# A change to a kernel

A Trainium2 kernel in raw Bass. Each change is traced through the code before it is run; then its result is given, and at the end why.

## The inputs

From the reference program:

~~~python
kernel_name = 'mk_seq_preln_d2_jaxref_r4_501be4'
~~~

The reference program's inputs, by name, type and shape:

~~~text
L0_attn_x: float32 [16, 512, 256]
L0_attn_u_w: float32 [256, 768]
L0_attn_u_b: float32 [768]
L0_attn_v_w: float32 [256, 768]
L0_attn_v_b: float32 [768]
L0_attn_o_w: float32 [768, 256]
L0_attn_o_b: float32 [256]
L0_attn_pos_w: float32 [1, 128]
L0_attn_pos_b: float32 [128]
L0_attn_lw0: float32 [128, 128]
L0_attn_lb0: float32 [128]
L0_attn_lw1: float32 [128, 128]
L0_attn_lb1: float32 [128]
L0_attn_lw2: float32 [128, 128]
L0_attn_lb2: float32 [128]
L0_attn_out_w: float32 [128, 768]
L0_attn_out_b: float32 [768]
L0_ffn_router_w: float32 [256, 16]
L0_ffn_wg_r: float32 [16, 256, 64]
L0_ffn_wu_r: float32 [16, 256, 64]
L0_ffn_wd_r: float32 [16, 64, 256]
L0_ffn_wg_s: float32 [2, 256, 128]
L0_ffn_wu_s: float32 [2, 256, 128]
L0_ffn_wd_s: float32 [2, 128, 256]
L1_attn_W_in: float32 [256, 1024]
L1_attn_conv_w: float32 [512, 4]
L1_attn_conv_b: float32 [512]
L1_attn_W_x: float32 [512, 96]
L1_attn_W_dt: float32 [64, 512]
L1_attn_b_dt: float32 [512]
L1_attn_A_log: float32 [512, 16]
L1_attn_D: float32 [512]
L1_attn_W_out: float32 [512, 256]
L1_ffn_W1: float32 [8, 512, 256]
L1_ffn_b1: float32 [8, 512]
L1_ffn_W2: float32 [8, 256, 512]
L1_ffn_b2: float32 [8, 256]
L1_ffn_Wg: float32 [8, 256]
L1_ffn_bg: float32 [8]
~~~

## The kernel

This version passes the check below. Parts that the changes do not touch are left out, as marked.

~~~python
from contextlib import ExitStack
import numpy as np
import concourse.bass as bass
from concourse import mybir
FP32 = mybir.dt.float32
BF16 = mybir.dt.bfloat16
F32R = mybir.dt.float32r
U32 = mybir.dt.uint32
ALU = mybir.AluOpType
ACT = mybir.ActivationFunctionType
AX = mybir.AxisListType
P = 128
B, L, E = 16, 512, 256
NT = L // P
KE = E // P
LN_EPS = 1e-5
R = 128
D1 = 768
NCG = D1 // P
SRMS_EPS = 1e-8
PAD = P - 1
ROW = PAD + L + 1
NJ = NT * B
# ... lines 24 to 27 left out
W1 = KE * H1 * P
W2 = H1 * E
W_ROW = W1 + W2 + H1 + E
TOKENS = B * L
SLOT = 2 * P
ROOM = TOKENS + SLOT
SLOTS = 2 * TOKENS // SLOT + E1 - 1
CT = 4
RING_T = 4
RING_C = 2
# ... lines 38 to 169 stand in the diff
    with ctx:
        def sb(name, shape, dt=FP32):
            return ctx.enter_context(nc.sbuf_tensor(name, shape, dt))
        def sem(name):
            spent.append(ctx.enter_context(nc.semaphore(name)))
            return spent[-1]
        ident = sb("t_ident", [P, P])
        half = sb("t_half", [P, NT])
        xnT = sb("t_xnT", [P, KE, B * L])
# ... lines 179 to 191 stand in the diff
        u_w = sb("t_u_w", [P, 2, KE, P])
        u_b = sb("t_u_b", [P, 2])
        u_act = sb("t_u_act", [P, 2, NT, P])
        conv = sb("t_conv", [P, 2, NT, P])
        gated = sb("t_gated", [P, 2, NT, P])
        zero = sb("t_zero", [1, L], BF16)
# ... lines 198 to 207 stand in the diff
        rstd_done = sem("t_rstd_done")
        xn_done = sem("t_xn_done")
        xnT_done = sem("t_xnT_done")
        xnT_out = sem("t_xnT_out")
        v_done = sem("t_v_done")
        v_biased = sem("t_v_biased")
        v_out = sem("t_v_out")
        T_used = sem("t_T_used")
        conv_out = sem("t_conv_out")
        stored = [sem(f"t_stored{r}") for r in range(RING_C)]
# ... lines 218 to 223 left out
        w_in = [sem(f"t_w_in{r}") for r in range(2)]
# ... lines 225 to 227 left out
        passed = sem("t_passed")
        block = ctx.enter_context(nc.Block())
        x_v = x_dram.rearrange("b (i p) e -> b p i e", p=P)
        LOADS = P // CT
        PER = CB // CT
        def groups(engine, group):
            group(0, 0, 1, False, True)
            with engine.Fori(0, NCG // 2 - 1) as pair:
                group(2 * pair + 1, 1, pair + 2, True, True)
                group(2 * pair + 2, 0, pair + 2, True, True)
# ... lines 238 to 250 left out
        @block.sync
        def _(sp):
            sp.dma_start(ident[:, :], c["ident"]).then_inc(const_in, 16)
            def load_weights(g, r):
                sp.dma_start(v_w[:, r, :, :], c["v_w"][bass.ds(g, 1), :, :, :].rearrange("o p k n -> p (o k) n"))\
                    .then_inc(w_in[r], 16)
                sp.dma_start(v_b[:, r, :], c["v_b"][bass.ds(g, 1), :].partition_broadcast(P)
                             .rearrange("p o n -> p (o n)")).then_inc(w_in[r], 16)
            def load_tiles(g, n):
                src = bass.AP(pad_dram.tensor, g * (P * ROW) + n * CT * ROW, [[1, PQ], [ROW, CT], [1, L + SHIFT]])
                loaded = slice(0, PQ) if n % 2 == 0 else slice(SHIFT, P)
                sp.dma_start(T[loaded, n % RING_T, :, :], src).then_inc(T_in[n % RING_T], 16)
            def store(g, m):
                sp.dma_start(conv_dram[bass.ds(g, 1), m, :, :, :].rearrange("o q p t -> p (o q) t"),
                             result[:, m % RING_C, :, :]).then_inc(stored[m % RING_C], 16)
            def load_gate_weights(g, r):
                sp.dma_start(u_w[:, r, :, :], c["u_w"][bass.ds(g, 1), :, :, :].rearrange("o p k n -> p (o k) n"))\
                    .then_inc(u_in[r], 16)
                sp.dma_start(u_b[:, r:r + 1], c["u_b"][bass.ds(g, 1), :, :].rearrange("o p n -> p (o n)")).then_inc(u_in[r], 16)
            def load_conv(g, b):
                sp.wait_ge(gated_done, g * B + max(b - 1, 0) + 1)
                sp.sem_inc(passed, 1)
                src = bass.AP(conv_dram.tensor, g * (P * NJ * P) + b * P, [[NJ * P, P], [B * P, NT], [1, P]])
                sp.dma_start(conv[:, b % 2, :, :], src).then_inc(conv_in[b % 2], 16)
            def store_gated(g, b):
                sp.wait_ge(gated_done, g * B + b + 2)
# ... lines 277 to 294 stand in the diff
                if m == 0:
                    for r in range(RING_C):
                        sp.wait_ge(stored[r], 16 * (g + 1) * (NM // RING_C) + 1)
                load_conv(g, m)
                if m:
                    store_gated(g, m - 1)
            def group(g, r, loads, before, after):
                if after:
# ... lines 303 to 322 left out
            groups(sp, group)
            for m in range(NM):
                gate(NCG - 1, m)
            store_gated(NCG - 1, B - 1)
            for r in range(2):
                sp.wait_ge(gated_stored[r], 16 * NCG * B // 2 + 1)
        @block.gpsimd
        def _(pool):
# ... lines 331 to 368 stand in the diff
                psum = v_bank[b % 2][:, :].rearrange("p (i n) -> p i n", n=P)
                nc.vector.tensor_tensor(v_sum[:, b % 2, :, :], psum,
                                        v_b[:, r, :].unsqueeze(1).to_broadcast([P, NT, P]), ALU.add)\
                    .then_inc(v_biased, 1)
            def widen(g, n):
                dve.wait_ge(T_in[n % RING_T], loads_of(g, n))
                nc.vector.tensor_copy(*second_quarter(n)).then_inc(T_half[1], 1)
            def fill(g, n):
# ... lines 377 to 387 stand in the diff
                dve.wait_ge(gated_stored[b % 2], 16 * (g * (B // 2) + b // 2) + 1)
                nc.vector.tensor_tensor(gated[:, b % 2, :, :], u_act[:, b % 2, :, :], conv[:, b % 2, ::-1, :],
                                        ALU.mult).then_inc(gated_done, 1)
            def group(g, r, loads, before, after):
                if after:
                    dve.wait_ge(w_in[1 - r], 32 * loads)
                for b in range(B):
                    ahead = PER * (b + 1)
                    if ahead < LOADS or after:
                        widen(g + ahead // LOADS, ahead % LOADS + 1)
                        fill(g + ahead // LOADS, ahead % LOADS)
                    if after:
                        add_bias(g + 1, 1 - r, b)
                    if before:
                        gate(g - 1, b)
            groups(dve, group)
            for b in range(B):
# ... lines 405 to 417 stand in the diff
                nc.scalar.activation(dst, v_sum[:, b % 2, :, :], ACT.Silu).then_inc(v_out, 1)
            def widen(g, n):
                act.wait_ge(T_in[n % RING_T], loads_of(g, n))
                nc.scalar.copy(*second_quarter(n)).then_inc(T_half[0], 1)
            def fill(g, n):
# ... lines 423 to 432 stand in the diff
                nc.scalar.activation(u_act[:, b % 2, :, ::-1], u_bank[b % 2][:, :].rearrange("p (i t) -> p i t", t=P),
                                     ACT.Silu, bias=u_b[:, r:r + 1]).then_inc(u_out, 1)
            def group(g, r, loads, before, after):
                if before:
                    act.wait_ge(u_in[1 - r], 32 * (loads - 1))
                if after:
                    act.wait_ge(T_used, g * LOADS + 1)
                for m in range(NM):
# ... lines 441 to 444 left out
                    if after:
                        activate(g + 1, 1 - r, m)
                    act.wait_ge(T_used, g * LOADS + PER * (m + 1) + 1)
                    if m >= RING_C:
                        act.wait_ge(stored[m % RING_C], 16 * (g * (NM // RING_C) + m // RING_C) + 1)
                    else:
                        act.wait_ge(stored[m % RING_C], 16 * (g * (NM // RING_C)) + 1)
                    nc.scalar.copy(result[:, m % RING_C, :, :].rearrange("p q t -> p (q t)"),
                                   conv_bank[m % NV][:, :]).then_inc(conv_out, 1)
                    if before:
                        gate(g - 1, 1 - r, m)
            groups(act, group)
            act.wait_ge(u_in[1], 16 * NCG)
            for b in range(B):
                gate(NCG - 1, 1, b)
# ... lines 460 to 475 stand in the diff
                    for k in range(KE):
                        last = nc.tensor.matmul(v_bank[b % 2][:, i * P:(i + 1) * P],
                                                xnT[:, k, b * L + i * P:b * L + (i + 1) * P], v_w[:, r, k, :],
# ... lines 479 to 486 stand in the diff
                m = n // PER
                if n % PER == 0:
                    nc.tensor.matmul(conv_bank[m % NV][:, :], zero[:, 0:P], zero[:, :], start=True, stop=False)
                at_t = n % 2 * SHIFT
                for lags in ((3, 2), (1, 0)):
                    for lag in lags:
                        for q in range(CT):
                            chan = n * CT + q
                            side, at = chan % 2 * NJ, chan % CB // 2 * P
                            last = nc.tensor.matmul(conv_bank[m % NV][side:side + NJ - lag * B, at:at + P],
                                                    V[r][:, chan, lag * B:NJ],
                                                    T[:, n % RING_T, q, at_t + lag * P:at_t + (lag + 1) * P],
                                                    start=False,
                                                    stop=(lag == 0 and chan % CB >= CB - 2))
                last.then_inc(T_used, 1)
            def gate(g, r, b):
                pe.wait_ge(u_out, g * B + max(b - 1, 0) + 1)
                for k in range(KE):
                    last = nc.tensor.matmul(u_bank[b % 2][:, :], u_w[:, r, k, :], xnT[:, k, b * L:(b + 1) * L],
                                            start=(k == 0), stop=(k == KE - 1))
                last.then_inc(u_done, 1)
            def group(g, r, loads, before, after):
                pe.wait_ge(v_out, (g + 1) * B + 1)
                if after:
                    pe.wait_ge(w_in[1 - r], 32 * loads)
# ... lines 512 to 522 left out
            pe.wait_ge(u_in[1], 16 * NCG)
# ... lines 524 to 531 left out
N = 16
# ... lines 533 to 537 left out
HALF = NB // 2
RING_A = 2
class Products:
    def __init__(self, sem, name, banks, order, ahead=0):
# ... lines 542 to 545 left out
        for i, key in enumerate(order):
            bank = i % len(banks)
# ... lines 548 to 555 left out
    def before(self, seq, *key):
        _, bank, nth = self.place[key]
# ... lines 558 to 564 left out
        self.engine, self.sem, self.per_seq, self.seq, self.n = engine, sem, per_seq, seq, 0
# ... lines 566 to 572 left out
def mixtures_and_scan(nc, c, x_dram, gated_dram, x3_dram, xn_dram, token_dram, table_dram, b_dram, filled, spent):
    ctx = ExitStack()
    with ctx:
        def sb(name, shape, dt=FP32):
            return ctx.enter_context(nc.sbuf_tensor(name, shape, dt))
        def sem(name):
            return ctx.enter_context(nc.semaphore(name))
        ident = sb("ident", [P, P])
        half = sb("half", [P, NT])
# ... lines 582 to 601 left out
        before = sb("before", [P, P], BF16)
# ... lines 603 to 605 left out
        def norm_buffers(name, x, xn, xT):
# ... lines 607 to 615 left out
            n.stat_done = sem(f"{name}_stat")
            n.var_done = sem(f"{name}_var")
            n.eps_added = sem(f"{name}_eps")
            n.rstd_done = sem(f"{name}_rstd_done")
            n.scaled = sem(f"{name}_scaled")
            n.offset_done = sem(f"{name}_offset_done")
            n.xn_done = sem(f"{name}_xn")
# ... lines 623 to 680 left out
        bank = [ctx.enter_context(nc.psum_tensor(f"bank{i}", [P, L], FP32)) for i in range(8)]
        pt = Products(sem, "pt", bank[0:4],
# ... lines 683 to 695 left out
        ph = Products(sem, "ph", bank[4:6],
# ... lines 697 to 699 left out
        loaded = sem("loaded")
# ... lines 701 to 711 left out
        passed = sem("passed")
        x_in = sem("x_in")
# ... lines 714 to 745 left out
        block = ctx.enter_context(nc.Block())
# ... lines 747 to 773 left out
        def _(sp):
            for dst, src in first_consts:
                sp.dma_start(dst, src).then_inc(entered, 16)
            def load_x(seq):
                sp.sem_inc(passed, 1)
                sp.dma_start(f0_x[:, :, :], x_dram[bass.ds(seq, 1), :, :].rearrange("o (i p) e -> p (o i) e", p=P))\
                    .then_inc(x_in, 16)
# ... lines 781 to 886 left out
        def _(pool):
# ... lines 888 to 896 left out
            def rstd(n, seq):
# ... lines 898 to 911 left out
            def softplus_low(seq, pair):
                pool.wait_ge(soft_lin, seq * NB + 2 * pair + 2)
                part = slice(2 * pair, 2 * pair + 2)
                nc.gpsimd.tensor_tensor(low, low, xc[:, part, :], ALU.mult).then_inc(soft_low, 1)
            def input_scale(seq, r, q, first):
# ... lines 917 to 920 left out
                part = slice(q * HALF, (q + 1) * HALF)
                nc.gpsimd.tensor_tensor(dtx[:, part, :], m_dt[r][:, part, :], m_xs[r][:, part, :], ALU.mult)\
                    .then_inc(dtx_done, 1)
            def inputs(seq, n, q, first):
# ... lines 925 to 930 left out
                part = slice(q * HALF, (q + 1) * HALF)
# ... lines 932 to 941 left out
            def gate(seq, r, q):
# ... lines 943 to 946 left out
                part = slice(q * HALF, (q + 1) * HALF)
# ... lines 948 to 986 left out
            def statistics(n, seq):
                for i in range(NT):
                    nc.vector.bn_stats(n.stats[:, i, :], n.x[:, i, :]).then_inc(n.stat_done, 1)
                dve.wait_ge(n.stat_done, (seq + 1) * NT)
                dve.sem_inc(passed, 1)
                for i in range(NT):
                    nc.vector.bn_aggr(n.moments[:, i, :], n.stats[:, i, :]).then_inc(n.var_done, 1)
# ... lines 994 to 1286 left out
            def normalise(n, seq):
                act.wait_ge(n.offset_done, seq + 1)
                act.wait_ge(n.rstd_done, seq + 1)
                for i in range(NT):
                    nc.scalar.activation(n.xn[:, i, :], n.x[:, i, :], ACT.Identity, bias=n.offset[:, i:i + 1],
                                         scale=n.rstd[:, i:i + 1]).then_inc(n.xn_done, 1)
# ... lines 1293 to 1460 left out
        def _(pe):
# ... lines 1462 to 1473 left out
            def product(t, key, out, pairs):
                pe.wait_ge(pt.free(*key), pt.before(t, *key))
                for k, (weights, moving) in enumerate(pairs):
                    last = nc.tensor.matmul(out, weights, moving, start=(k == 0), stop=(k == len(pairs) - 1))
                last.then_inc(pt.ready, 1)
            def logits(n, t, name, which, weights, experts):
# ... lines 1480 to 1482 left out
                for i in range(NT):
                    for k in range(KE):
                        last = nc.tensor.matmul(pt.psum("logits", which)[:, i * experts:(i + 1) * experts],
# ... lines 1486 to 1488 left out
            def transpose_comb(t):
                pe.wait_ge(r0.comb_done, t + 1)
                pe.wait_ge(pt.free("combT"), pt.before(t, "combT"))
                for i in range(NT):
                    comb = r0.comb[:, i, :, :].rearrange("p a n -> p (a n)")
                    last = nc.tensor.matmul(pt.psum("combT")[0:comb.shape[1], i * P:(i + 1) * P], comb,
                                            ident[:, :], start=True, stop=True)
                last.then_inc(pt.ready, 1)
            def outputs(t, k):
# ... lines 1498 to 1500 left out
                for i in (2 * k, 2 * k + 1):
# ... lines 1502 to 1504 left out
                    last = nc.tensor.matmul(out, one_row[:, :], o_b[:, :], start=False, stop=True)
# ... lines 1506 to 1533 left out
            def weights_C(t):
# ... lines 1535 to 1537 left out
                for i in range(NT):
                    last = nc.tensor.transpose(pt.psum("CT")[:, i * 2 * N:(i + 1) * 2 * N],
# ... lines 1540 to 1548 left out
            def leave(t, r, k):
                pe.wait_ge(y_done, 2 * (t - 2))
                pe.wait_ge(pt.free("out", k), pt.before(t, "out", k))
                for i in (2 * k, 2 * k + 1):
                    for j in range(NB):
                        last = nc.tensor.matmul(pt.psum("out", k)[:, i % 2 * E:(i % 2 + 1) * E],
# ... lines 1555 to 1564 left out
            def state(seq, n, i):
                pe.wait_ge(scanned, (seq * N + n + 1) * NB)
                pe.wait_ge(ph.free("h", n, i), ph.before(seq, "h", n, i))
                for j in range(NB):
                    last = nc.tensor.transpose(ph.psum("h", n, i)[:, j * P:(j + 1) * P],
                                               m_h[n % 2][:, j, i * P:(i + 1) * P], ident[:, :])
                last.then_inc(ph.ready, 1)
            def turn_back(seq, j):
# ... lines 1573 to 1576 left out
                for i in range(NT):
                    last = nc.tensor.transpose(ph.psum("y", j)[:, i * P:(i + 1) * P],
# ... lines 1579 to 1686 left out
RING_W = 5
# ... lines 1688 to 1690 left out
LEVELS = TOKENS // SLOT
def experts(nc, c, xn_dram, token_dram, table_dram, filled, out_dram):
    ctx = ExitStack()
    with ctx:
        def sb(name, shape, dt=FP32):
            return ctx.enter_context(nc.sbuf_tensor(name, shape, dt))
        def sem(name):
            return ctx.enter_context(nc.semaphore(name))
        ident = sb("e_ident", [P, P])
        room = sb("e_room", [P, E1])
        steps = sb("e_steps", [P, LEVELS])
# ... lines 1702 to 1713 left out
        last = sb("e_last", [P, 1])
# ... lines 1715 to 1738 left out
        bank = [ctx.enter_context(nc.psum_tensor(f"e_bank{i}", [P, 2, SLOT], FP32)) for i in range(8)]
        xT_bank, z_bank, y_bank = bank[0:2], bank[2:6], bank[6:8]
        turned_bank = y_bank[0]
        loaded = sem("e_loaded")
        step = sem("e_step")
# ... lines 1744 to 1747 left out
        passed = sem("e_passed")
        w_in = [sem(f"e_w_in{r}") for r in range(RING_W)]
# ... lines 1750 to 1757 left out
        summed = sem("e_summed")
        block = ctx.enter_context(nc.Block())
# ... lines 1760 to 1774 left out
        def _(sp):
            for dst, src in consts:
                sp.dma_start(dst, src).then_inc(loaded, 16)
        @block.gpsimd
        def _(pool):
            pool.wait_ge(tables, 2)
            nc.gpsimd.indirect_dma_start(
                out=tokens[:, :, :].rearrange("p n o -> p (n o)"), out_offset=None,
                in_=token_dram.rearrange("(r n) o -> r (n o)", n=SLOT),
                in_offset=bass.IndirectOffsetOnAxis(ap=block_row[:, 0:1], axis=0)).then_inc(tokens_in, 16)
            def fetch_weights(t):
                r = t % RING_W
                if t >= RING_W:
                    pool.wait_ge(summed, t - RING_W + 1)
                nc.gpsimd.indirect_dma_start(
                    out=w[:, r, :], out_offset=None, in_=table_dram,
                    in_offset=bass.IndirectOffsetOnAxis(ap=w_row[:, t:t + 1], axis=0)).then_inc(w_in[r], 16)
            def fetch_rows(t):
# ... lines 1793 to 1795 left out
                for a in range(2):
                    nc.gpsimd.indirect_dma_start(
                        out=xg[:, r, a, :], out_offset=None, in_=xn_dram.rearrange("b t e -> (b t) e"),
                        in_offset=bass.IndirectOffsetOnAxis(ap=x_row[:, a, t:t + 1], axis=0)).then_inc(xg_in[r], 16)
            def add_rows(t):
# ... lines 1801 to 1804 left out
                for a in range(2):
                    nc.gpsimd.indirect_dma_start(
# ... lines 1807 to 1809 left out
                        bounds_check=TOKENS - 1, oob_is_err=False, compute_op=ALU.add).then_inc(y_added, 16)
# ... lines 1811 to 1826 left out
        def _(dve):
            done = [0]
            def mark(instruction):
                instruction.then_inc(step, 1)
                done[0] += 1
            def settled():
                dve.wait_ge(step, done[0])
            dve.wait_ge(loaded, 16 * len(consts))
# ... lines 1835 to 1860 left out
            shape = [P, SLOTS, E1 - 1]
# ... lines 1862 to 1887 left out
            for t in range(SLOTS):
                dve.wait_ge(y_done, t + 1)
                dve.wait_ge(w_in[t % RING_W], 16 * (t // RING_W + 1))
                if t >= 2:
                    dve.wait_ge(y_out, 2 * (t - 1))
                nc.vector.tensor_tensor(y_sum[:, t % 2, :, :], y_bank[t % 2][:, :, :],
                                        b2_of(t).unsqueeze(1).to_broadcast([P, 2, E]), ALU.add).then_inc(summed, 1)
                dve.wait_ge(summed, t + 1)
                if t >= RING_Y:
                    dve.wait_ge(y_added, added(t - RING_Y))
                for a in range(2):
                    nc.vector.tensor_scalar(y[:, t % RING_Y, a, :], y_sum[:, t % 2, a, :], weight[:, a, t:t + 1],
                                            None, ALU.mult).then_inc(y_out, 1)
        @block.scalar
        def _(act):
            def copy_xT(t):
                act.wait_ge(xT_done, t + 1)
                if t >= 2:
                    act.wait_ge(z_done, H1 * (t - 1))
                nc.scalar.copy(xT[:, t % 2, :, :], xT_bank[t % 2][:, :, :]).then_inc(xT_out, 1)
            copy_xT(0)
            copy_xT(1)
            for t in range(SLOTS):
                for j in range(H1):
                    act.wait_ge(z_done, H1 * t + j // 2 * 2 + 2)
                    act.wait_ge(w_in[t % RING_W], 16 * (t // RING_W + 1))
                    if t >= 2:
                        act.wait_ge(y_done, t - 1)
                    nc.scalar.activation(h[:, t % 2, j, :], z_bank[t % 2 * 2 + j // 2][:, j % 2, :], ACT.Relu,
                                         bias=b1_of(t, j)).then_inc(h_out, 1)
                if t + 2 < SLOTS:
                    copy_xT(t + 2)
        @block.tensor
        def _(pe):
            def turn_x(t):
                pe.wait_ge(xg_in[t % RING_X], 32 * (t // RING_X + 1))
                if t >= 2:
                    pe.wait_ge(xT_out, t - 1)
                for k in range(KE):
                    for a in range(2):
                        last_one = nc.tensor.transpose(xT_bank[t % 2][:, k, a * P:(a + 1) * P],
                                                       xg[:, t % RING_X, a, k * P:(k + 1) * P], ident[:, :])
                last_one.then_inc(xT_done, 1)
            def first_layer(t):
                pe.wait_ge(xT_out, t + 1)
                pe.wait_ge(w_in[t % RING_W], 16 * (t // RING_W + 1))
                for j in range(H1):
                    if t >= 2:
                        pe.wait_ge(h_out, H1 * (t - 2) + j // 2 * 2 + 2)
                    for k in range(KE):
                        last_one = nc.tensor.matmul(z_bank[t % 2 * 2 + j // 2][:, j % 2, :], w1_of(t, k, j),
                                                    xT[:, t % 2, k, :], start=(k == 0), stop=(k == KE - 1))
                    last_one.then_inc(z_done, 1)
            def second_layer(t):
                if t >= 2:
                    pe.wait_ge(summed, t - 1)
# ... lines 1944 to 1951 left out
            pe.wait_ge(loaded, 16 * len(consts))
            pe.wait_ge(tokens_in, 16)
            for a in range(2):
                for w_or_id in range(2):
                    turned = nc.tensor.transpose(turned_bank[:, a, w_or_id * P:(w_or_id + 1) * P],
                                                 tokens[:, a * P:(a + 1) * P, w_or_id], ident[:, :])
            turned.then_inc(tokens_turned, 1)
            turn_x(0)
            turn_x(1)
            first_layer(0)
            for t in range(SLOTS):
                if t + 2 < SLOTS:
                    turn_x(t + 2)
                if t + 1 < SLOTS:
                    first_layer(t + 1)
                second_layer(t)
STEPS_F0, STEPS_M, STEPS_F1 = 20, 10, 24
# ... lines 1969 to 1977 stand in the diff
    table = nc.dram_tensor("table", (E1 * P, W_ROW), FP32, kind="Internal").ap()
    with ExitStack() as ctx:
        filled = ctx.enter_context(nc.sbuf_tensor("filled", [P, E1], FP32))
        mixtures_and_scan(nc, a, a["x"], gated, out, xn, token, table, b_rows, filled, spent)
        experts(nc, a, xn, token, table, filled, out)
def arrays_of(w):
    def f(name):
        return np.asarray(w[name])
    def rows(m):
        return np.ascontiguousarray(m.reshape(-1, P, m.shape[-1]).transpose(1, 0, 2))
    def columns(v):
        return np.ascontiguousarray(v.reshape(-1, P).T)
    def grouped(m):
        return np.ascontiguousarray(m.reshape(-1, P, m.shape[1] // P, P).transpose(2, 1, 0, 3))
    a = {
        "x": f("L0_attn_x"),
        "x_back": np.ascontiguousarray(f("L0_attn_x").reshape(B, NT, P, E)[:, :, ::-1]).reshape(B, L, E),
        "ident": np.eye(P, dtype=np.float32),
        "positions": columns(np.arange(L, dtype=np.float32)),
        "decay": np.power(np.float32(0.99), np.arange(L, dtype=np.float32)).astype(np.float32),
        "pos_w": f("L0_attn_pos_w")[0], "pos_b": f("L0_attn_pos_b"),
        "layer_w": np.stack([f(f"L0_attn_lw{i}") for i in range(3)], axis=1),
        "layer_b": np.stack([f(f"L0_attn_lb{i}") for i in range(3)]),
        "out_w": f("L0_attn_out_w"), "out_b": columns(f("L0_attn_out_b")),
# ... lines 2002 to 2044 left out
~~~

## The check

Each version is built for the chip and then run in the instruction-level simulator with its race detector on. The run must end, and the outputs must be finite and agree with the reference within bounds. A version can fail by a data race, a semaphore race, a deadlock, NaN or inf, wrong values, a read of memory that it has not written, or a refusal by the build. The simulator fills memory that was never written with NaN and refuses most reads of bytes that still belong to an earlier tile. The race detector takes semaphore waits and drains, with what follows from them, as order. Queue order serves between TensorE's matmuls and transposes, except in the row-tile case below; on another engine it does not order a compute instruction's write after an earlier compute instruction's read, whatever the distance. It also counts as data races, when nothing orders them, two engines on one PSUM bank and 32-partition quadrant, reads included; two matmuls from different row tiles of one tiling mode into one bank and quadrant; and two Pool instructions in which different Q7 cores both read or both write the same 16 partitions, the cores being counted from each operand's start partition. A wait on an engine's compute instruction covers its earlier compute instructions. Most reads of SBUF or PSUM bytes last written under another tensor's name are refused, padding included.

## Change 1, to the kernel above

~~~diff
--- before.py
+++ after.py
@@ -38,132 +38,6 @@
 PH = P // 2
 PQ = P // 4
 SHIFT = P - PQ
-def position_coefficients(nc, c, pad_dram):
-    spent = []
-    ctx = ExitStack()
-    with ctx:
-        def sb(name, shape, dt=FP32):
-            return ctx.enter_context(nc.sbuf_tensor(name, shape, dt))
-        def sem(name):
-            spent.append(ctx.enter_context(nc.semaphore(name)))
-            return spent[-1]
-        ident = sb("p_ident", [P, P])
-        positions = sb("p_positions", [P, NT])
-        first_w = sb("p_first_w", [P, R])
-        first_b = sb("p_first_b", [P, R])
-        layer_w = sb("p_layer_w", [P, 3, R])
-        layer_b = sb("p_layer_b", [P, 3, R])
-        out_w = sb("p_out_w", [P, D1])
-        out_b = sb("p_out_b", [P, NCG])
-        decay = sb("p_decay", [P, L])
-        h = sb("p_h", [P, NT, R])
-        square = sb("p_square", [P, NT, R])
-        norm = sb("p_norm", [P, NT])
-        rms = sb("p_rms", [P, NT])
-        inverse = sb("p_inverse", [P, NT])
-        active = sb("p_active", [P, NT, R])
-        activeT = sb("p_activeT", [P, L])
-        raw = sb("p_raw", [P, NCG, L])
-        padded = sb("p_padded", [P, NCG, ROW])
-        pT = ctx.enter_context(nc.psum_tensor("p_pT", [P, L], FP32))
-        pH = ctx.enter_context(nc.psum_tensor("p_pH", [P, NT, R], FP32))
-        pC = [ctx.enter_context(nc.psum_tensor(f"p_pC{i}", [P, L], FP32)) for i in range(2)]
-        loaded = sem("p_loaded")
-        h_ready = sem("p_h_ready")
-        squared = sem("p_squared")
-        summed = sem("p_summed")
-        rooted = sem("p_rooted")
-        step = sem("p_step")
-        active_ready = sem("p_active")
-        turned = sem("p_turned")
-        turned_out = sem("p_turned_out")
-        layer_done = sem("p_layer_done")
-        coef_done = sem("p_coef_done")
-        coef_out = sem("p_coef_out")
-        zeroed = sem("p_zeroed")
-        decayed = sem("p_decayed")
-        stored = sem("p_stored")
-        block = ctx.enter_context(nc.Block())
-        @block.sync
-        def _(sp):
-            for dst, src in ((ident[:, :], c["ident"]), (positions[:, :], c["positions"]),
-                             (first_w[:, :], c["pos_w"].partition_broadcast(P)),
-                             (first_b[:, :], c["pos_b"].partition_broadcast(P)),
-                             (layer_w[:, :, :], c["layer_w"]),
-                             (layer_b[:, :, :], c["layer_b"].partition_broadcast(P)),
-                             (out_w[:, :], c["out_w"]), (out_b[:, :], c["out_b"]),
-                             (decay[:, :], c["decay"].partition_broadcast(P))):
-                sp.dma_start(dst, src).then_inc(loaded, 16)
-            sp.wait_ge(decayed, NCG)
-            sp.dma_start(pad_dram.rearrange("(g p) r -> p g r", p=P), padded[:, :, :]).then_inc(stored, 16)
-            sp.wait_ge(stored, 16)
-        @block.gpsimd
-        def _(pool):
-            nc.gpsimd.memset(padded[:, :, :], 0.0).then_inc(zeroed, 1)
-        @block.vector
-        def _(dve):
-            steps = 0
-            dve.wait_ge(loaded, 16 * 9)
-            for i in range(NT):
-                nc.vector.scalar_tensor_tensor(h[:, i, :], first_w[:, :], positions[:, i:i + 1], first_b[:, :],
-                                               ALU.mult, ALU.add).then_inc(h_ready, 1)
-            for layer in range(4):
-                dve.wait_ge(h_ready, NT if layer == 0 else NT + layer)
-                nc.vector.tensor_tensor(square[:, :, :], h[:, :, :], h[:, :, :], ALU.mult).then_inc(squared, 1)
-                dve.wait_ge(squared, layer + 1)
-                nc.vector.tensor_reduce(norm[:, :], square[:, :, :], AX.X, ALU.add).then_inc(summed, 1)
-                dve.wait_ge(rooted, layer + 1)
-                nc.vector.tensor_scalar(rms[:, :], rms[:, :], float(R) ** -0.5, SRMS_EPS, ALU.mult,
-                                        ALU.add).then_inc(step, 1)
-                steps += 1
-                dve.wait_ge(step, steps)
-                nc.vector.reciprocal(inverse[:, :], rms[:, :]).then_inc(step, 1)
-                steps += 1
-                dve.wait_ge(step, steps)
-                for i in range(NT):
-                    nc.vector.tensor_scalar(active[:, i, :], h[:, i, :], inverse[:, i:i + 1], 0.0, ALU.mult,
-                                            ALU.max).then_inc(active_ready, 1)
-                if layer < 3:
-                    dve.wait_ge(layer_done, layer + 1)
-                    dve.wait_ge(active_ready, NT * (layer + 1))
-                    bias = layer_b[:, layer:layer + 1, :].to_broadcast([P, NT, R])
-                    nc.vector.tensor_tensor(h[:, :, :], pH[:, :, :], bias, ALU.add).then_inc(h_ready, 1)
-            dve.wait_ge(zeroed, 1)
-            for g in range(NCG):
-                dve.wait_ge(coef_out, g + 1)
-                nc.vector.tensor_tensor(padded[:, g, PAD:PAD + L], raw[:, g, :], decay[:, :],
-                                        ALU.mult).then_inc(decayed, 1)
-        @block.scalar
-        def _(act):
-            for layer in range(4):
-                act.wait_ge(summed, layer + 1)
-                nc.scalar.activation(rms[:, :], norm[:, :], ACT.Sqrt).then_inc(rooted, 1)
-                act.wait_ge(turned, layer + 1)
-                nc.scalar.copy(activeT[:, :], pT[:, :]).then_inc(turned_out, 1)
-            for g in range(NCG):
-                act.wait_ge(coef_done, g + 1)
-                nc.scalar.activation(raw[:, g, :], pC[g % 2][:, :], ACT.Identity,
-                                     bias=out_b[:, g:g + 1]).then_inc(coef_out, 1)
-        @block.tensor
-        def _(pe):
-            pe.wait_ge(loaded, 16 * 9)
-            for layer in range(4):
-                pe.wait_ge(active_ready, NT * (layer + 1))
-                for i in range(NT):
-                    last = nc.tensor.transpose(pT[:, i * P:(i + 1) * P], active[:, i, :], ident[:, :])
-                last.then_inc(turned, 1)
-                pe.wait_ge(turned_out, layer + 1)
-                if layer < 3:
-                    for i in range(NT):
-                        last = nc.tensor.matmul(pH[:, i, :], activeT[:, i * P:(i + 1) * P], layer_w[:, layer, :],
-                                                start=True, stop=True)
-                    last.then_inc(layer_done, 1)
-            for g in range(NCG):
-                if g >= 2:
-                    pe.wait_ge(coef_out, g - 1)
-                nc.tensor.matmul(pC[g % 2][:, :], out_w[:, g * P:(g + 1) * P], activeT[:, :],
-                                 start=True, stop=True).then_inc(coef_done, 1)
-    return spent
 def toeplitz_unit(nc, c, x_dram, pad_dram, conv_dram, gated_dram):
     spent = []
     ctx = ExitStack()
@@ -179,13 +53,30 @@
         V = [sb(f"t_V{r}", [P, P, NJ]) for r in range(2)]
         T = sb("t_T", [P, RING_T, CT, L + SHIFT])
         result = sb("t_result", [P, RING_C, CB // 2, P])
-        x = sb("t_x", [P, 2, NT, E])
-        xn = T[:, :, :, :].rearrange("p r a f -> p (r a f)")[:, 0:2 * NT * E]\
-            .rearrange("p (r i e) -> p r i e", r=2, e=E)
-        stats = sb("t_stats", [P, 2, NT, 6])
-        moments = sb("t_moments", [P, 2, NT, 2])
-        shifted = sb("t_shifted", [P, 2, NT])
-        rstd = sb("t_rstd", [P, 2, NT])
+        T_flat = T[:, :, :, :].rearrange("p r a f -> p (r a f)")
+        x, xn = (T_flat[:, k * 4 * NT * E:(k + 1) * 4 * NT * E].rearrange("p (r i e) -> p r i e", r=4, e=E)
+                 for k in range(2))
+        later = V[1][:, :, :].rearrange("p c j -> p (c j)")
+        taken = [0]
+        def part(size):
+            taken[0] += size
+            return later[:, taken[0] - size:taken[0]]
+        padded = part(NCG * ROW).rearrange("p (g r) -> p g r", r=ROW)
+        p_h, square, active = (part(NT * R).rearrange("p (i n) -> p i n", n=R) for _ in range(3))
+        activeT = part(L)
+        p_decay = part(L)
+        out_w = part(D1)
+        layer_w, layer_b = (part(3 * R).rearrange("p (k n) -> p k n", n=R) for _ in range(2))
+        first_w, first_b = part(R), part(R)
+        positions = sb("t_positions", [P, NT])
+        out_b = sb("t_out_b", [P, NCG])
+        norm = sb("t_norm", [P, NT])
+        rms = sb("t_rms", [P, NT])
+        inverse = sb("t_inverse", [P, NT])
+        stats = sb("t_stats", [P, 4, NT, 6])
+        moments = sb("t_moments", [P, 4, NT, 2])
+        shifted = sb("t_shifted", [P, 4, NT])
+        rstd = sb("t_rstd", [P, 4, NT])
         v_w = sb("t_v_w", [P, 2, KE, P])
         v_b = sb("t_v_b", [P, 2, P])
         v_sum = sb("t_v_sum", [P, 2, NT, P])
@@ -198,10 +89,27 @@
         bank = [ctx.enter_context(nc.psum_tensor(f"t_bank{i}", [P, L], FP32)) for i in range(8)]
         v_bank, conv_bank, u_bank = bank[0:2], bank[2:6], bank[6:8]
         NV = len(conv_bank)
+        turn_bank = conv_bank
+        pT, p_out = u_bank[0], (u_bank[0], u_bank[1])
+        pH = u_bank[1][:, :].rearrange("p (i n) -> p i n", n=R)
         const_in = sem("t_const_in")
+        p_loaded = sem("p_loaded")
+        h_ready = sem("p_h_ready")
+        squared = sem("p_squared")
+        summed = sem("p_summed")
+        rooted = sem("p_rooted")
+        p_step = sem("p_step")
+        active_ready = sem("p_active")
+        turned = sem("p_turned")
+        turned_out = sem("p_turned_out")
+        layer_done = sem("p_layer_done")
+        coef_done = sem("p_coef_done")
+        zeroed = sem("p_zeroed")
+        decayed = sem("p_decayed")
+        p_stored = sem("p_stored")
         half_set = sem("t_half_set")
         zero_set = sem("t_zero_set")
-        x_in = [sem(f"t_x_in{r}") for r in range(2)]
+        x_in = [sem(f"t_x_in{r}") for r in range(4)]
         stat_done = sem("t_stat")
         var_done = sem("t_var")
         eps_added = sem("t_eps")
@@ -277,18 +185,26 @@
                 sp.sem_inc(passed, 1)
                 sp.dma_start(gated_dram[bass.ds(g, 1), :, b, :].rearrange("o p t -> p (o t)"),
                              gated[:, b % 2, :, :].rearrange("p i t -> p (i t)")).then_inc(gated_stored[b % 2], 16)
+            def load_x(b):
+                sp.dma_start(x[:, b % 4, :, :], x_v[b, :, :, :]).then_inc(x_in[b % 4], 16)
+            p_consts = [(positions[:, :], c["positions"]), (first_w, c["pos_w"].partition_broadcast(P)),
+                        (first_b, c["pos_b"].partition_broadcast(P)), (layer_w, c["layer_w"]),
+                        (layer_b, c["layer_b"].partition_broadcast(P)), (out_w, c["out_w"]), (out_b[:, :], c["out_b"]),
+                        (p_decay, c["decay"].partition_broadcast(P))]
+            for b in range(2):
+                load_x(b)
+            for dst, src in p_consts:
+                sp.dma_start(dst, src).then_inc(p_loaded, 16)
+            for b in range(2, 4):
+                load_x(b)
             load_weights(0, 0)
-            def load_x(pair, r):
-                sp.dma_start(x[:, r, :, :], x_v[bass.ds(2 * pair + r, 1), :, :, :].rearrange("o p i e -> p (o i) e"))\
-                    .then_inc(x_in[r], 16)
-            for r in range(2):
-                load_x(0, r)
-            with sp.Fori(1, B // 2) as pair:
-                for r in range(2):
-                    sp.wait_ge(xn_done, (2 * pair + r - 1) * NT + 1)
-                    sp.sem_inc(passed, 1)
-                    load_x(pair, r)
+            for b in range(4, B):
+                sp.wait_ge(xn_done, (b - 3) * NT + 1)
+                load_x(b)
+            sp.wait_ge(decayed, NCG)
+            sp.dma_start(pad_dram.rearrange("(g p) r -> p g r", p=P), padded).then_inc(p_stored, 16)
             sp.wait_ge(xnT_done, B + 1)
+            sp.wait_ge(p_stored, 16)
             for n in range(RING_T):
                 load_tiles(0, n)
             def gate(g, m):
@@ -331,38 +247,71 @@
             nc.gpsimd.memset(half[:, :], -0.5).then_inc(half_set, 1)
             nc.gpsimd.memset(zero[:, :], 0.0).then_inc(zero_set, 1)
             pool.wait_ge(half_set, 1)
-            with pool.Fori(0, B // 2) as pair:
-                for r in range(2):
-                    pool.wait_ge(var_done, (2 * pair + r + 1) * NT)
-                    pool.sem_inc(passed, 1)
-                    nc.gpsimd.tensor_scalar(shifted[:, r, :], moments[:, r, :, 1], LN_EPS, None,
-                                            ALU.add).then_inc(eps_added, 1)
-                    pool.wait_ge(eps_added, 2 * pair + r + 1)
-                    nc.gpsimd.tensor_tensor(rstd[:, r, :], shifted[:, r, :], half[:, :], ALU.pow)\
-                        .then_inc(rstd_done, 1)
+            nc.gpsimd.memset(padded, 0.0).then_inc(zeroed, 1)
+            for b in range(B):
+                r = b % 4
+                pool.wait_ge(var_done, (b + 1) * NT)
+                if b >= 4:
+                    pool.wait_ge(xn_done, (b - 3) * NT + 1)
+                nc.gpsimd.tensor_scalar(shifted[:, r, :], moments[:, r, :, 1], LN_EPS, None, ALU.add)\
+                    .then_inc(eps_added, 1)
+                pool.wait_ge(eps_added, b + 1)
+                nc.gpsimd.tensor_tensor(rstd[:, r, :], shifted[:, r, :], half[:, :], ALU.pow).then_inc(rstd_done, 1)
         @block.vector
         def _(dve):
             for s in (xn_done, xnT_done, xnT_out, v_done, v_biased, v_out, T_used, conv_out, *stored,
                       u_done, u_out, gated_done, *gated_stored):
                 dve.sem_inc(s, 1)
-            with dve.Fori(0, B // 2) as pair:
-                for r in range(2):
-                    s = 2 * pair + r
-                    dve.wait_ge(x_in[r], (pair + 1) * 16)
-                    for i in range(NT):
-                        nc.vector.bn_stats(stats[:, r, i, :], x[:, r, i, :]).then_inc(stat_done, 1)
-                    dve.wait_ge(stat_done, (s + 1) * NT)
-                    dve.sem_inc(passed, 1)
-                    for i in range(NT):
-                        nc.vector.bn_aggr(moments[:, r, i, :], stats[:, r, i, :]).then_inc(var_done, 1)
-                for r in range(2):
-                    s = 2 * pair + r
-                    dve.wait_ge(rstd_done, s + 1)
-                    dve.wait_ge(var_done, (s + 1) * NT)
-                    dve.wait_ge(xnT_done, 2 * pair + 1)
-                    for i in range(NT):
-                        nc.vector.tensor_scalar(xn[:, r, i, :], x[:, r, i, :], moments[:, r, i, 0:1],
-                                                rstd[:, r, i:i + 1], ALU.subtract, ALU.mult).then_inc(xn_done, 1)
+            def statistics(b):
+                r = b % 4
+                dve.wait_ge(x_in[r], 16 * (b // 4 + 1))
+                for i in range(NT):
+                    nc.vector.bn_stats(stats[:, r, i, :], x[:, r, i, :]).then_inc(stat_done, 1)
+                dve.wait_ge(stat_done, (b + 1) * NT)
+                if b >= 4:
+                    dve.wait_ge(xn_done, (b - 3) * NT + 1)
+                for i in range(NT):
+                    nc.vector.bn_aggr(moments[:, r, i, :], stats[:, r, i, :]).then_inc(var_done, 1)
+            def normalise(b):
+                r = b % 4
+                dve.wait_ge(rstd_done, b + 1)
+                dve.wait_ge(var_done, (b + 1) * NT)
+                if b >= 4:
+                    dve.wait_ge(xnT_done, b - 2)
+                for i in range(NT):
+                    nc.vector.tensor_scalar(xn[:, r, i, :], x[:, r, i, :], moments[:, r, i, 0:1], rstd[:, r, i:i + 1],
+                                            ALU.subtract, ALU.mult).then_inc(xn_done, 1)
+            def first_rows():
+                dve.wait_ge(p_loaded, 16 * 8)
+                for i in range(NT):
+                    nc.vector.scalar_tensor_tensor(p_h[:, i, :], first_w, positions[:, i:i + 1], first_b,
+                                                   ALU.mult, ALU.add).then_inc(h_ready, 1)
+            def squares(layer):
+                dve.wait_ge(h_ready, NT + layer)
+                nc.vector.tensor_tensor(square, p_h, p_h, ALU.mult).then_inc(squared, 1)
+                dve.wait_ge(squared, layer + 1)
+                nc.vector.tensor_reduce(norm[:, :], square, AX.X, ALU.add).then_inc(summed, 1)
+            def activate_rows(layer):
+                dve.wait_ge(rooted, layer + 1)
+                nc.vector.tensor_scalar(rms[:, :], rms[:, :], float(R) ** -0.5, SRMS_EPS, ALU.mult, ALU.add)\
+                    .then_inc(p_step, 1)
+                dve.wait_ge(p_step, 2 * layer + 1)
+                nc.vector.reciprocal(inverse[:, :], rms[:, :]).then_inc(p_step, 1)
+                dve.wait_ge(p_step, 2 * layer + 2)
+                for i in range(NT):
+                    nc.vector.tensor_scalar(active[:, i, :], p_h[:, i, :], inverse[:, i:i + 1], 0.0, ALU.mult, ALU.max)\
+                        .then_inc(active_ready, 1)
+            def next_rows(layer):
+                dve.wait_ge(layer_done, layer + 1)
+                dve.wait_ge(active_ready, NT * (layer + 1))
+                bias = layer_b[:, layer:layer + 1, :].to_broadcast([P, NT, R])
+                nc.vector.tensor_tensor(p_h, pH, bias, ALU.add).then_inc(h_ready, 1)
+            def decayed_rows(g):
+                if g == 0:
+                    dve.wait_ge(zeroed, 1)
+                dve.wait_ge(coef_done, g + 1)
+                nc.vector.scalar_tensor_tensor(padded[:, g, PAD:PAD + L], p_out[g % 2][:, :], out_b[:, g:g + 1], p_decay,
+                                               ALU.add, ALU.mult).then_inc(decayed, 1)
             def add_bias(g, r, b):
                 dve.wait_ge(v_done, g * B + b + 2)
                 dve.wait_ge(v_out, g * B + max(b - 1, 0) + 1)
@@ -377,11 +326,26 @@
                 dve.wait_ge(T_in[n % RING_T], loads_of(g, n))
                 dve.wait_ge(T_half[0], g * (LOADS // 2) + n // 2 + 1)
                 nc.vector.tensor_copy(*other_half(n)).then_inc(T_full[0], 1)
+            dve.wait_ge(w_in[0], 32)
+            for at in range(B + 4):
+                if at < B:
+                    statistics(at)
+                if at == 1:
+                    first_rows()
+                    squares(0)
+                if at in (2, 4, 6, 8):
+                    activate_rows(at // 2 - 1)
+                if at in (3, 5, 7):
+                    next_rows((at - 3) // 2)
+                    squares((at - 1) // 2)
+                if 9 <= at < 9 + NCG:
+                    decayed_rows(at - 9)
+                if 1 <= at <= B:
+                    normalise(at - 1)
+                if at >= 4:
+                    add_bias(0, 0, at - 4)
             widen(0, 1)
             fill(0, 0)
-            dve.wait_ge(w_in[0], 32)
-            for b in range(B):
-                add_bias(0, 0, b)
             def gate(g, b):
                 dve.wait_ge(u_out, g * B + b + 2)
                 dve.wait_ge(conv_in[b % 2], 16 * (g * (B // 2) + b // 2 + 1))
@@ -405,13 +369,16 @@
                 gate(NCG - 1, b)
         @block.scalar
         def _(act):
-            with act.Fori(0, B // 2) as pair:
-                for r in range(2):
-                    act.wait_ge(xnT_done, 2 * pair + r + 2)
-                    act.sem_inc(passed, 1)
-                    for k in range(KE):
-                        nc.scalar.copy(xnT[:, k, bass.ds((2 * pair + r) * L, L)],
-                                       bank[2 * r + k][:, :]).then_inc(xnT_out, 1)
+            def copy_turned(b):
+                act.wait_ge(xnT_done, b + 2)
+                for k in range(KE):
+                    nc.scalar.copy(xnT[:, k, b * L:(b + 1) * L], turn_bank[b % 2 * 2 + k][:, :]).then_inc(xnT_out, 1)
+            def root(layer):
+                act.wait_ge(summed, layer + 1)
+                nc.scalar.activation(rms[:, :], norm[:, :], ACT.Sqrt).then_inc(rooted, 1)
+            def copy_active(layer):
+                act.wait_ge(turned, layer + 1)
+                nc.scalar.copy(activeT, pT[:, :]).then_inc(turned_out, 1)
             def activate(g, r, b):
                 act.wait_ge(v_biased, g * B + b + 2)
                 dst = V[r][:, :, :].rearrange("p c (i b) -> p i c b", b=B)[:, ::-1, :, b]
@@ -423,10 +390,17 @@
                 act.wait_ge(T_in[n % RING_T], loads_of(g, n))
                 act.wait_ge(T_half[1], g * (LOADS // 2) + n // 2 + 1)
                 nc.scalar.copy(*other_half(n)).then_inc(T_full[1], 1)
+            for at in range(B + 4):
+                if at in (1, 3, 5, 7):
+                    root((at - 1) // 2)
+                if at in (2, 4, 6, 8):
+                    copy_active(at // 2 - 1)
+                if 1 <= at <= B:
+                    copy_turned(at - 1)
+                if at >= 4:
+                    activate(0, 0, at - 4)
             widen(0, 0)
             fill(0, 1)
-            for b in range(B):
-                activate(0, 0, b)
             def gate(g, r, b):
                 act.wait_ge(u_done, g * B + b + 2)
                 act.wait_ge(gated_done, g * B + max(b - 1, 0) + 1)
@@ -460,16 +434,32 @@
         @block.tensor
         def _(pe):
             pe.wait_ge(const_in, 16)
-            with pe.Fori(0, B // 2) as pair:
-                for r in range(2):
-                    pe.wait_ge(xn_done, (2 * pair + r + 1) * NT + 1)
-                    pe.wait_ge(xnT_out, 2 * KE * pair + 1)
-                    for k in range(KE):
-                        for i in range(NT):
-                            last = nc.tensor.transpose(bank[2 * r + k][:, i * P:(i + 1) * P],
-                                                       xn[:, r, i, k * P:(k + 1) * P], ident[:, :])
-                    last.then_inc(xnT_done, 1)
-            pe.wait_ge(xnT_out, KE * B + 1)
+            def turn_x(b):
+                pe.wait_ge(xn_done, (b + 1) * NT + 1)
+                if b >= 2:
+                    pe.wait_ge(xnT_out, KE * (b - 1) + 1)
+                for k in range(KE):
+                    for i in range(NT):
+                        last = nc.tensor.transpose(turn_bank[b % 2 * 2 + k][:, i * P:(i + 1) * P],
+                                                   xn[:, b % 4, i, k * P:(k + 1) * P], ident[:, :])
+                last.then_inc(xnT_done, 1)
+            def turn_active(layer):
+                pe.wait_ge(active_ready, NT * (layer + 1))
+                for i in range(NT):
+                    last = nc.tensor.transpose(pT[:, i * P:(i + 1) * P], active[:, i, :], ident[:, :])
+                last.then_inc(turned, 1)
+            def layer_rows(layer):
+                pe.wait_ge(turned_out, layer + 1)
+                for i in range(NT):
+                    last = nc.tensor.matmul(pH[:, i, :], activeT[:, i * P:(i + 1) * P], layer_w[:, layer, :],
+                                            start=True, stop=True)
+                last.then_inc(layer_done, 1)
+            def coefficients(g):
+                pe.wait_ge(turned_out, 4)
+                if g >= 2:
+                    pe.wait_ge(decayed, g - 1)
+                nc.tensor.matmul(p_out[g % 2][:, :], out_w[:, g * P:(g + 1) * P], activeT, start=True, stop=True)\
+                    .then_inc(coef_done, 1)
             def values(g, r, b):
                 pe.wait_ge(v_biased, g * B + max(b - 1, 0) + 1)
                 for i in range(NT):
@@ -479,8 +469,19 @@
                                                 start=(k == 0), stop=(k == KE - 1))
                 last.then_inc(v_done, 1)
             pe.wait_ge(w_in[0], 32)
-            for b in range(B):
-                values(0, 0, b)
+            pe.wait_ge(p_loaded, 16 * 8)
+            for at in range(1, B + 4):
+                if at in (3, 5, 7):
+                    layer_rows((at - 3) // 2)
+                if at in (2, 4, 6, 8):
+                    turn_active(at // 2 - 1)
+                if 9 <= at < 9 + NCG:
+                    coefficients(at - 9)
+                if at <= B:
+                    turn_x(at - 1)
+                if 3 <= at < 3 + B:
+                    pe.wait_ge(xnT_out, KE * (at - 2) + 1)
+                    values(0, 0, at - 3)
             pe.wait_ge(zero_set, 1)
             def convolve(g, r, n):
                 pe.wait_ge(T_full[n % 2], g * (LOADS // 2) + n // 2 + 1)
@@ -1969,9 +1970,8 @@
 def build(nc, a, out):
     pad = nc.dram_tensor("pad_coefficients", (D1, ROW), FP32, kind="Internal").ap()
     gated = nc.dram_tensor("gated", (NCG, P, B, L), FP32, kind="Internal").ap()
-    spent = position_coefficients(nc, a, pad)
     conv = nc.dram_tensor("convolved", (NCG, NM, CB // 2, P, P), FP32, kind="Internal").ap()
-    spent += toeplitz_unit(nc, a, a["x_back"], pad, conv, gated)
+    spent = toeplitz_unit(nc, a, a["x_back"], pad, conv, gated)
     xn = nc.dram_tensor("xn", (B, L, E), FP32, kind="Internal").ap()
     token = nc.dram_tensor("token", (E1 * ROOM, 2), FP32, kind="Internal").ap()
     b_rows = nc.dram_tensor("b_rows", (2, N, L), FP32, kind="Internal").ap()
~~~

### Trace

1. Hunks in order.
   - `position_coefficients` goes, with its tensors, semaphores and block.
   - `x` and `xn` become views of `T` (4 slots each), and the coefficient buffers become pieces of `V[1]` via `part`. `stats`, `moments`, `shifted` and `rstd` grow to 4 slots.
   - `turn_bank = conv_bank` (banks 2 to 5). `pT`, `p_out` and `pH` use banks 6 and 7. There are fourteen `p_*`-family semaphores and four `x_in`.
   - SP: unrolled `load_x`, 8 `p_consts`, store of `padded`.
   - Pool: memset of `padded`, unrolled rstd.
   - DVE: a 20-trip schedule. ScalarE: `copy_turned`, `root`, `copy_active`, `activate`. PE: `turn_x`, `turn_active`, `layer_rows`, `coefficients`, `values`.
   - `build`: `spent` comes from `toeplitz_unit` alone.

2. Do the views fit? `V[1]` has P*NJ = 128*64 = 8192 words per partition. The parts are 6*640 = 3840, 3*512 = 1536, 512, 512, 768, 2*384 = 768 and 2*128 = 256, in total exactly 8192. `T` has 4*4*608 = 9728 words, and `x` plus `xn` take 8192. SBUF shrinks in this function: `t_x` (8 KiB per partition) goes and only small tensors come.

3. Loads. `x_in[r]` is awaited at `16 * (b // 4 + 1)`. `load_x(4)` waits `xn_done >= 5`. DVE adds 1 to `xn_done` first, so 5 means `normalise(0)` is complete, and that had waited for load 0. Thus two loads never share a semaphore in flight, and slot 0 is free of readers. For b=15 the wait is 49, which is `normalise(11)`. There are eight `p_consts` and both waits are `16 * 8`, the full count that the Trainium skill's DMA page demands.

4. Statistics ring. Does `bn_stats(4)` overwrite stats that `bn_aggr(0)` may still read? DVE waited `var_done >= 4` in `normalise(0)` at trip 1, before trip 4. `bn_aggr(4)` overwrites `moments` after `xn_done >= 5`; its Pool reader precedes `rstd_done`, which `normalise(0)` awaited. Pool's `shifted` and `rstd` writes at b=4 also wait `xn_done >= 5`, covering both the pow and the normalise readers. The `moments`, `shifted` and `rstd` slots are closed by `if b >= 4:`.

5. `xn` slot and turn banks. `normalise(4)` waits `xnT_done >= 2`, base 1 plus `turn_x(0)`. `turn_x(2)` writes banks 2 and 3 after `xnT_out >= 3`, base 1 plus two copies of b=0. `copy_turned(b)` waits b+2. At b=15, `turn_x` waits 29, which is copy 13. The base increments on `xnT_done` cannot be overtaken: PE first waits `xn_done >= 5`, produced after all the DVE `sem_inc` lines.

6. `values(0,0,b)` runs at trip b+3 after `xnT_out >= KE*(b+1)+1`, so `xnT` columns of b are written. `v_bank` reuse at b=2 waits `v_biased >= 2`, the completed `add_bias(0)`. The last `values` waits `xnT_out >= 33`, which replaces the removed `pe.wait_ge(xnT_out, KE * B + 1)`. Convolution therefore reuses banks 2 to 5 after every copy.

7. Coefficient chain hazards on DVE, where queue order does not order a write after a read.
   - `norm`: `squares(l+1)` follows the `rooted` wait, so ScalarE has read it.
   - `square`: its reduce is complete once `rooted` is seen.
   - `p_h`: `next_rows` waits `active_ready`, covering the multiply and earlier readers.
   - `inverse`: the same `active_ready` wait.
   - `active`: PE's transpose precedes `layer_done`.
   - `rms`: ScalarE's next `root` waits `summed`, issued after DVE waited `p_step >= 2l+2`.
   - `activeT`: `copy_active(l)` waits `turned`, a PE increment after `layer_rows(l-1)`.
   
   Counts agree: `h_ready` 4, 5, 6, 7; `active_ready` 4, 8, 12, 16; `p_step` 1 to 8.

8. Banks 6 and 7. Does `turn_active(1)` hit ScalarE's read of `pT`? `layer_rows(0)` already waited `turned_out >= 1`. Does `layer_rows(1)` hit DVE's read of `pH`? `turn_active(1)` waited `active_ready >= 8`, which follows `next_rows(0)` through `h_ready`. `coefficients(0)` writes bank 6 after `turned_out >= 4`. `coefficients(1)` writes bank 7 after `active_ready >= 16`, past `next_rows(2)`. `coefficients(2)` waits `decayed >= 1`, `coefficients(5)` waits 4. No two engines share a bank unordered. Later gate products follow `T_full`, hence `T_in`, `p_stored` and `decayed >= 6`.

9. Is the fused `decayed_rows` legal and right? It takes one PSUM tensor `p_out`, a [P,1] scalar `out_b`, and SBUF `p_decay`: (psum + bias) * decay, the former two steps. The VectorE rule of at most one PSUM tensor input holds on the Trainium skill's PSUM page. `zeroed` orders the memset before the first slice write, and the other columns stay zero. The matmuls use all 128 partitions, each with `start=True, stop=True` on its own columns, so cleared `has_written` bits cost nothing.

10. Deadlock over the interleaving.
   - Trip 1: DVE does `squares(0)` before `normalise(0)`; ScalarE does `root(0)` then `copy_turned(0)`; PE `turn_x(0)` follows the normalise.
   - Trip 2: `activate_rows(0)` needs `root(0)`; PE `turn_active(0)`; ScalarE `copy_active(0)` precedes `copy_turned(1)`.
   - Trip 3: `next_rows(0)` needs `layer_rows(0)`, which PE puts first in its trip 3 and which needs only trip-2 work.
   - Trip 4: `statistics(4)` needs SP's `load_x(4)`, free after trip 1; `add_bias(0)` needs `values(0)` of PE trip 3.
   - Trip 9: `decayed_rows(0)` needs `coefficients(0)`, which needs `copy_active(3)` of trip 8.
   - Trip 14 ends the coefficients; trip 19 does `add_bias(15)`, fed by `values(15)` at PE trip 18.
   
   Pool needs `var_done` and an older `xn_done` only. SP issues `load_weights` and `p_consts` before any wait that depends on them. No cycle.

11. Overlay release. `load_tiles` rewrites `T` after `xnT_done >= 17`, which follows every read of `x` and `xn`, and after `p_stored >= 16`, so `pad_dram` is complete. `V[1]` is first rewritten by `activate(1, 1, 0)`. Does that wait for SP's read of `padded`? ScalarE's own `widen(0, 0)` comes earlier and waits `T_in[0]`, whose DMA SP issues after `sp.wait_ge(p_stored, 16)`. That also covers `out_w` and `activeT` through `coef_done` and `decayed`. Views belong to the same named tensors, so no foreign-name bytes are read.

12. Removed `passed` increments meet no printed wait. The use of `spent` in the later phase is left out; the list still holds every semaphore of this function. Its consumer cannot be judged here.

13. The riskiest access is ScalarE's overwrite of `V[1]` against the `padded` store; `sp.wait_ge(p_stored, 16)` ahead of the tile loads closes it. No fault was found on any printed line, so the forecast is a pass, with a residue for the unseen parts.

Verdict before the run: it passes the check (chance of passing: 88 in 100).

### Result

The version passed the check. It also gave the right result on a Trainium2 chip.

## Why change 1 passed

A near version deadlocked:

~~~text
DeadlockException: Deadlock detected!
simulate(): machine quiescent with 18 timeline(s) still parked — deadlock:
  core 0 I-2031: parked on SemWait { wait: SyncWait { sync_type: semaphore, id: 122, ant_name: Some("t_var"), wait_mode: sem_ge_imm, wait_value: Some(44), wait_reg: None }, receive_overhead_ns: 8 }
  core 0 I-2319: parked on SemWait { wait: SyncWait { sync_type: semaphore, id: 111, ant_name: Some("p_coef_done"), wait_mode: sem_ge_imm, wait_value: Some(1), wait_reg: None }, receive_overhead_ns: 7 }
[cut]
~~~

From that version to this one:

~~~diff
--- before.py
+++ after.py
@@ -476,8 +476,8 @@
                 if at in (2, 4, 6, 8):
                     turn_active(at // 2 - 1)
+                if 9 <= at < 9 + NCG:
+                    coefficients(at - 9)
                 if at <= B:
                     turn_x(at - 1)
-                if 9 <= at < 9 + NCG:
-                    coefficients(at - 9)
                 if 3 <= at < 3 + B:
                     pe.wait_ge(xnT_out, KE * (at - 2) + 1)
~~~

The place most likely to break is trip 9, where PE and DVE each hold an item the other needs. DVE issues `decayed_rows(0)` before `normalise(8)`, and the former waits `coef_done >= 1`. PE's `turn_x(8)` waits `xn_done >= 37`, that is 9 * 4 + 1, which `normalise(8)` completes. In this version PE issues `coefficients(at - 9)` before `turn_x(at - 1)`. It needs only `turned_out >= 4`, from `copy_active(3)` at trip 8, so `coef_done` rises and DVE goes on.

The near version had `turn_x` first. PE then waits for `normalise(8)`, DVE stands at `decayed_rows(0)` ahead of it, and `coefficients(0)` stands behind PE's wait. The message shows a wait on `p_coef_done` for 1, which matches `decayed_rows(0)`. The wait on `t_var` for 44 matches Pool at b=10: `statistics(9)` at trip 9 brings the count to 40, and `statistics(10)` is never reached. PE's own parked line is not in the printed part, so its wait on `xn_done` is not named; it follows from the code, since `xn_done` cannot pass 33 (1 + 8 * 4) while DVE stands at `decayed_rows(0)`, and `turn_x(8)` needs 37.

The deciding rule comes from the code: an engine stopped at a wait issues nothing that its program puts later. The message shows DVE's side of the cycle, and the differing lines are only this order.

The trace in hindsight. Step 10 decided it, but only in part: at trip 9 it said `decayed_rows(0)` "needs `coefficients(0)`, which needs `copy_active(3)` of trip 8", and left out that PE must issue it ahead of `turn_x(8)`. That order is the line that saves the case.

Step 10 is false in "Pool needs `var_done` and an older `xn_done` only": Pool also waits `half_set` and `eps_added`, both raised by its own instructions, so no cycle follows.

Step 11 leaned on `loads_of`, which is left out; step 12 named the unseen use of `spent`. The simulator pass settles both doubts for the simulator, and the chip run gave the right result.

To carry over. When two chains are interleaved into per-trip schedules on several engines, check in each trip that a producer such as `coefficients` is issued before any wait on its engine that depends on work its consumer's engine issues after the consumer.
